# A change to a kernel

A Trainium2 kernel in raw Bass. Each change is traced through the code before it is run; then its result is given, and at the end why.

## The inputs

From the reference program:

~~~python
kernel_name = 'mk_flamingo_gated_d1_seqx_r4_9675d2'
~~~

The reference program's inputs, by name, type and shape:

~~~text
x: float32 [4, 1024, 256]
ctx_768: float32 [4, 64, 192]
mask_BxS2_bk0: bool [4, 64]
g_xattn: float32 [1]
g_ffn: float32 [1]
L0_xattn_ln_x_g: float32 [192]
L0_xattn_ln_x_b: float32 [192]
L0_xattn_ln_l_g: float32 [256]
L0_xattn_ln_l_b: float32 [256]
L0_xattn_qn_g: float32 [64]
L0_xattn_kn_g: float32 [64]
L0_xattn_Wq: float32 [256, 256]
L0_xattn_Wkv: float32 [512, 192]
L0_xattn_Wlkv: float32 [512, 256]
L0_xattn_Wo: float32 [256, 256]
L0_xattn_bo: float32 [256]
L0_ffn_w_router: float32 [256, 8]
L0_ffn_w1: float32 [8, 256, 1024]
L0_ffn_b1: float32 [8, 1024]
L0_ffn_w2: float32 [8, 1024, 256]
L0_ffn_b2: float32 [8, 256]
~~~

## The kernel

This version passes the check below. Parts that the changes do not touch are left out, as marked.

~~~python
from contextlib import ExitStack
import concourse.bass as bass
from concourse import mybir
F32 = mybir.dt.float32
F32R = mybir.dt.float32r
BF16 = mybir.dt.bfloat16
I32 = mybir.dt.int32
U8 = mybir.dt.uint8
ALU = mybir.AluOpType
ACT = mybir.ActivationFunctionType
AX = mybir.AxisListType.X
P = 128
def flamingo_gated_layer(nc, x, ctx_768, mask, g_xattn, g_ffn, ln_x_g, ln_x_b, ln_l_g, ln_l_b, qn_g, kn_g,
                         Wq, Wkv, Wlkv, Wo, bo, w_router, w1, b1, w2, b2, out):
    B, S, D = x.shape
    _, SC, DC = ctx_768.shape
    DH = qn_g.shape[0]
    H = Wq.shape[0] // DH
    NE = w_router.shape[1]
    HID = w1.shape[2]
    T = S // P
    NT = T + 1
    EC = D // P
    PAIRS = H // 2
    PC = 3 * P
    HALF = S // 2
    HT = T // 2
    KT = NT
    WINDOWS = PAIRS * B
    UNITS = 2 * KT
    GROUPS = UNITS // 2
# ... lines 32 to 34 left out
    SUMS = 9
    LEAD = 7
    BLOCK = 32
# ... lines 38 to 40 left out
    TM = 256
    MH = TM // P
    NTOK = B * S
    REGION = NTOK + TM
    ROW = D + 2
    HC = HID // P
    NTILES = 2 * NTOK // TM + NE - 1
    routed = nc.dram_tensor("routed", (NE * REGION, ROW), F32).ap()
    total = nc.dram_tensor("total", (NTOK + TM, D), F32).ap()
    persistent = ExitStack()
    with persistent, nc.allow_non_contiguous_dma(reason="columns of parameters, a few bytes each"):
        pad_rows = persistent.enter_context(nc.sbuf_tensor("pad_rows", [P, MH, ROW], F32))
        pad_at = persistent.enter_context(nc.sbuf_tensor("pad_at", [P, NE], I32))
# ... lines 54 to 58 left out
        ident = persistent.enter_context(nc.sbuf_tensor("ident", [P, P], F32))
# ... lines 60 to 63 left out
        K1 = persistent.enter_context(nc.sbuf_tensor("K1", [P, H, S + P], F32R))
# ... lines 65 to 73 left out
        with ExitStack() as ctx:
            def sb(name, shape, dt=F32):
                return ctx.enter_context(nc.sbuf_tensor(name, shape, dt))
            def sem(name):
                return ctx.enter_context(nc.semaphore(name))
            w_hi = sb("w_hi", [P, EC, PAIRS * PC], F32R)
            w_lo = sb("w_lo", [P, EC, PAIRS * PC], F32R)
# ... lines 81 to 87 stand in the diff
            bl = sb("bl", [P, EC])
            gx = sb("gx", [P, 2])
            bx = sb("bx", [P, 2])
# ... lines 91 to 93 left out
            qg_row = sb("qg_row", [P, DH])
            kg_row = sb("kg_row", [P, DH])
# ... lines 96 to 103 stand in the diff
            expert_id = sb("expert_id", [P, NE])
            region0 = sb("region0", [P, NE])
            token_id = sb("token_id", [P, T])
            cr = sb("cr", [SC, DC])
# ... lines 108 to 111 left out
            var_in = sb("var_in", [P, NT])
# ... lines 113 to 115 left out
            xb = sb("xb", [P, 2, T, D])
# ... lines 117 to 127 left out
            ones32 = sb("ones32", [P, DH])
# ... lines 129 to 131 left out
            den = sb("den", [P, 2, HALF])
            den_inv = sb("den_inv", [P, HALF // BLOCK])
            att = sb("att", [P, PAIRS, S])
            yT = sb("yT", [P, EC, S])
# ... lines 136 to 140 left out
            lg = sb("lg", [P, T, NE])
# ... lines 142 to 147 left out
            eq = sb("eq", [P, T, NE])
            cand = sb("cand", [P, T, NE])
# ... lines 150 to 157 stand in the diff
            slot_i = sb("slot_i", [P, 2, T], I32)
            tiles_i = sb("tiles_i", [P, NE], I32)
# ... lines 160 to 177 left out
            psO = [ctx.enter_context(nc.psum_tensor(f"psO{i}", [P, HALF], F32)) for i in range(2)]
# ... lines 179 to 186 left out
            pool_const = sem("pool_const")
            dve_const = sem("dve_const")
# ... lines 189 to 197 left out
            rstd_ready = sem("rstd_ready")
            xn_ready = sem("xn_ready")
# ... lines 200 to 206 stand in the diff
            banks = [psF[0][:], psF[1][:], psS[0][:, 0, :], psS[0][:, 1, :], psS[1][:, 0, :], psS[1][:, 1, :], psO[0][:], psO[1][:]]
            first_banks = (2, 3, 4, 5, 6, 7, 0, 1, 6)
# ... lines 209 to 218 left out
            exp_done = sem("exp_done")
            av_done = sem("av_done")
# ... lines 221 to 227 stand in the diff
            o_done = sem("o_done")
            x2_stored = sem("x2_stored")
# ... lines 230 to 232 left out
            rstd2_ready = sem("rstd2_ready")
            y_ready = sem("y_ready")
# ... lines 235 to 240 stand in the diff
            rank_done = sem("rank_done")
            base_ready = sem("base_ready")
# ... lines 243 to 250 left out
            pads_known = sem("pads_known")
            rows_known = sem("rows_known")
            pads_filled = sem("pads_filled")
# ... lines 254 to 260 stand in the diff
            def tile_at(g):
                c = g + LEAD
                return c if NT <= c < TILES else None
# ... lines 264 to 266 left out
            def mid_uses(w, i):
                b = w // 2
                if w == 0 and i == 6:
                    return [("wo",)]
                if w % 2 == 0 and b >= 1:
                    if i < 4:
                        return [("out", b - 1, i)]
                    if i in (7, 8):
                        return [("turn", b - 1, 2 * (i - 7))]
                if w % 2 == 1 and b + 1 < B and i < 5:
                    return [("norm", b + 1, i)]
# ... lines 278 to 304 stand in the diff
                before[name] = sum(bank_of[other] == k for other in before)
            def bank(name):
                return banks[bank_of[name]]
            def wait_bank_free(pe, name):
                if before[name] > 0:
                    pe.wait_ge(bank_read[bank_of[name]], before[name])
            def wait_bank_read(eng, name):
                eng.wait_ge(bank_read[bank_of[name]], before[name] + 1)
# ... lines 313 to 351 left out
            def _(sp):
# ... lines 353 to 379 left out
                for e in range(NE):
                    at = sp.value_load(pad_at[0:1, e:e + 1], min_val=0, max_val=NE * REGION - TM)
                    sp.dma_start(routed[bass.ds(at, TM)].rearrange("(m p) r -> p m r", p=P), pad_rows[:]).then_inc(pads_filled, 16)
# ... lines 383 to 385 left out
                sp.wait_ge(scattered, B * (32 * T))
                sp.dma_start(xrow, routed[bass.ds(row, TM)].rearrange("(m p) r -> p m r", p=P)).then_inc(x_loaded, 16)
                sp.wait_ge(x2_stored, 16 * B)
                sp.wait_ge(dump_zeroed, 16)
                sp.wait_ge(raw_loaded, 64)
# ... lines 391 to 397 stand in the diff
                                   pattern=[[-1, P]], channel_multiplier=1).then_inc(ident_ready, 1)
# ... lines 399 to 409 stand in the diff
                pool.iota(iota_i[:, 8:16], [[P, 8]], base=0, channel_multiplier=1).then_inc(iota_done, 1)
                pool.iota(tile_i[:], [[1, NTILES]], base=0, channel_multiplier=0).then_inc(iota_done, 1)
                pool.engine_nop().then_inc(zero_ready, 1)
                def norm_root(b):
                    pool.wait_ge(var_ready, b + 1)
                    pool.tensor_tensor(rstd[:], var_in[:], minus_half[:, 0:NT], ALU.pow).then_inc(rstd_ready, 1)
# ... lines 416 to 424 left out
                def scatter(b, first, count):
                    if first == 0:
                        pool.wait_ge(slots_ready, b + 1)
                        pool.wait_ge(y2_ready, 2 * b + 2)
                    for n in range(first, first + count):
                        t, k = divmod(n, 2)
                        pool.indirect_dma_start(routed, bass.IndirectOffsetOnAxis(ap=slot_i[:, k, t:t + 1], axis=0),
                                                rows[k][:, t, :], None,
                                                bounds_check=NE * REGION - 1).then_inc(scattered, 16)
# ... lines 434 to 436 left out
                for g in range(NG):
                    w, i = divmod(g, GROUPS)
                    b = w // 2
# ... lines 440 to 456 stand in the diff
            @block.scalar
            def _(act):
                column = lambda v: v.rearrange("(d a) -> d a", a=1)
                wide = lambda v: v.rearrange("(a d) -> a d", a=1)
                for dst, src in (
                    (qg[0:DH, :], column(qn_g)), (qg[DH:P, :], column(qn_g)),
                    (kg[0:DH, :], column(kn_g)), (kg[DH:P, :], column(kn_g)),
# ... lines 464 to 470 stand in the diff
                    (gx[0:DC - P, 1:2], column(ln_x_g[P:DC])), (bx[0:DC - P, 1:2], column(ln_x_b[P:DC])),
# ... lines 472 to 478 stand in the diff
                    src, dst, _ = list(weight_groups())[n]
                    act.wait_ge(wT_done, n + 1)
                    act.activation(dst, src, ACT.Copy).then_inc(w_hi_ready, 1)
                def output_weights():
                    act.wait_ge(wT_done, CUTS + 1)
                    act.activation(wo[:], bank(("wo",)).rearrange("p (c n) -> p c n", c=EC),
                                   ACT.Copy).then_inc(bank_read[bank_of["wo",]], 1)
# ... lines 486 to 523 left out
                def second_rows(b, part):
                    t = slice(part * HT, part * HT + HT)
                    act.wait_ge(y_ready, b * T + HT * (part + 1))
                    act.activation(rows[1][:, t, 0:D], rows[0][:, t, 0:D], ACT.Copy).then_inc(y2_ready, 1)
# ... lines 528 to 538 left out
                def heads_hi(c):
# ... lines 540 to 543 left out
                    act.activation(k_hi[:, f, cols], k_src, ACT.Copy).then_inc(qk_hi_ready, 1)
                def turned_rows(b, j):
                    name = ("turn", b, j)
                    hb, c = divmod(j, EC)
# ... lines 548 to 553 stand in the diff
                def take_values(k):
                    act.wait_ge(av_done, KT * (k + 1))
                    if k > 0:
                        act.wait_ge(att_ready, k)
                    act.activation(o_sb[:], psO[0][:], ACT.Copy).then_inc(o_taken, 1)
                def probabilities(u):
                    kt, b = u % KT, u // (2 * UNITS)
# ... lines 561 to 587 left out
                for g in range(NG):
                    w, i = divmod(g, GROUPS)
                    b = w // 2
                    if w % 2 == 0 and b >= 1 and i == 8:
# ... lines 592 to 599 stand in the diff
                        take_values(2 * w)
                    if turned_at(g) is not None:
                        heads_hi(turned_at(g))
                    if tile_at(g) is not None:
                        read_projection(tile_at(g))
                    if w % 2 == 1 and b + 1 < B and i < 5:
                        norm_hi(b + 1, i)
                    if g == 6:
                        output_weights()
# ... lines 609 to 626 stand in the diff
                act.wait_ge(raw_loaded, 64)
                for raw, hi, _ in w1_parts + w2_parts:
                    act.activation(hi, raw, ACT.Copy).then_inc(first_hi_ready, 1)
            @block.vector
            def _(dve):
                def norm_stats(b, part):
                    dve.wait_ge(x_half_loaded[part], b * 16 + 16)
                    for t in range(part * HT, part * HT + HT):
                        dve.bn_stats(stats[:, t, :], xr[:, t, :]).then_inc(stat_ready, 1)
                    if part == 1:
                        dve.wait_ge(seq_loaded, b * 32 + 32)
                        dve.bn_stats(stats[0:SC, T, :], cr[:]).then_inc(stat_ready, 1)
                def norm_variance(b):
                    dve.wait_ge(stat_ready, b * NT + NT)
                    if b > 0:
                        dve.wait_ge(xn_ready, b * 3)
                    for t in range(T):
                        dve.bn_aggr(mv[:, t, :], stats[:, t, :])
                    dve.bn_aggr(mv[0:SC, T, :], stats[0:SC, T, :]).then_inc(mv_ready, 1)
                    dve.wait_ge(mv_ready, b + 1)
                    dve.tensor_scalar(var_in[:, 0:T], mv[:, 0:T, 1], 1.0 + EPS, EPS * EPS, ALU.mult, ALU.add)
                    dve.tensor_scalar(var_in[0:SC, T:NT], mv[0:SC, T, 1:2], EPS, None, ALU.add).then_inc(var_ready, 1)
                def norm_offsets(b):
                    dve.wait_ge(rstd_ready, b + 1)
                    dve.scalar_tensor_tensor(out=off[:, 0:T], in0=mv[:, 0:T, 0], scalar=-1.0, in1=rstd[:, 0:T], op0=ALU.mult, op1=ALU.mult)
                    dve.scalar_tensor_tensor(out=off[0:SC, T:NT], in0=mv[0:SC, T, 0:1], scalar=-1.0, in1=rstd[0:SC, T:NT], op0=ALU.mult,
                                             op1=ALU.mult).then_inc(off_ready, 1)
                def second_offsets(b):
                    dve.wait_ge(rstd2_ready, b + 1)
                    dve.scalar_tensor_tensor(out=off2[:], in0=mv2[:, :, 0], scalar=-1.0, in1=rstd2[:], op0=ALU.mult,
                                             op1=ALU.mult).then_inc(off2_ready, 1)
# ... lines 658 to 665 left out
                def mask_to_bias(b):
                    m = mask_bias[:, b % 2:b % 2 + 1]
                    dve.tensor_scalar(m, mask_u8[:], 3e38, -3e38, ALU.mult, ALU.add).then_inc(mask_cut, 1)
                    dve.wait_ge(mask_cut, b + 1)
                    dve.tensor_tensor(m, m, shift[0:SC, :], ALU.min).then_inc(mask_ready, 1)
# ... lines 671 to 679 left out
                def scale_heads(c):
                    p, n, h = (P, slice(0, 2 * P), slice(0, 4)) if c % NT < T else (SC, slice(P, 2 * P), slice(2, 4))
                    heads = h.stop - h.start
                    dve.wait_ge(rr_ready, c + 1)
                    if c >= 2:
                        dve.wait_ge(qkT_done, c - 1)
                    dve.tensor_tensor(
                        qkd[0:p, c % 2, n].rearrange("p (h d) -> p h d", d=DH),
                        bank(("tile", c))[0:p, n].rearrange("p (h d) -> p h d", d=DH),
                        rr[0:p, c % 2, h].unsqueeze(2).to_broadcast([p, heads, DH]), ALU.mult).then_inc(qkd_ready, 1)
# ... lines 690 to 697 left out
                def add_probabilities(u):
# ... lines 699 to 703 left out
                    if k == 1 and j >= 2:
                        dve.wait_ge(sums_done, j - 1)
                    if k > 1:
                        dve.wait_ge(p_added, j * (SUMS - 1) + (k - 1))
                    total = p_sum[0:p, j % 2, :]
                    dve.tensor_tensor(total, p_ring[0:p, (u - 1) % RING, :] if k == 1 else total, p_ring[0:p, u % RING, :],
# ... lines 710 to 718 stand in the diff
                                  den_inv[:].unsqueeze(2).to_broadcast([P, HALF // BLOCK, BLOCK])).then_inc(den_ready, 1)
                    dve.wait_ge(den_ready, k + 1)
                    dve.wait_ge(o_taken, k + 1)
# ... lines 722 to 730 stand in the diff
                        ins = dve.scalar_tensor_tensor(out=xt, in0=bank(name)[:, n * D:(n + 1) * D], scalar=gate[:, 0:1], in1=xt,
                                                       op0=ALU.mult, op1=ALU.add)
                    ins.then_inc(bank_read[bank_of[name]], 1)
                def second_stats(b, q):
                    wait_bank_read(dve, ("out", b, q))
                    for t in (2 * q, 2 * q + 1):
                        dve.bn_stats(st2[:, t, :], xb[:, b % 2, t, :]).then_inc(st2_ready, 1)
# ... lines 738 to 755 left out
                def stepper(b, done):
                    step = [done]
                    def then_step(ins):
                        step[0] += 1
                        ins.then_inc(route, 1)
# ... lines 761 to 770 stand in the diff
                def router_softmax(b):
                    then_step = stepper(b, 2)
                    dve.wait_ge(ez_ready, b + 1)
                    then_step(dve.tensor_reduce(psum_[:], pe_[:], AX, ALU.add))
                    then_step(dve.reciprocal(psum_[:], psum_[:]))
                    then_step(dve.tensor_tensor(prob[:], pe_[:], wide(psum_[:]), ALU.mult))
                def router_largest(b, k):
                    then_step = stepper(b, 5 + 6 * k)
# ... lines 779 to 783 left out
                    then_step(dve.tensor_tensor(hot[:, k], cand[:], wide(pick[:, k, :]), ALU.is_equal))
                    if k == 0:
                        then_step(dve.scalar_tensor_tensor(out=prob2[:], in0=hot[:, 0], scalar=-2.0, in1=prob[:], op0=ALU.mult,
# ... lines 787 to 793 stand in the diff
                        ins = dve.tensor_scalar(rows[k][:, :, D + 1:D + 2].rearrange("p t a -> p (t a)"), top[:, k, :], gate[:, 1:2],
                                                None, ALU.mult)
                    then_step(ins)
                    dve.tensor_scalar(token_id[:], token_id[:], float(S), None, ALU.add)
                def router_slots(b):
# ... lines 799 to 818 stand in the diff
                norm_variance(0)
                dve.wait_ge(iota_done, 3)
# ... lines 821 to 826 stand in the diff
                dve.scalar_tensor_tensor(out=gqk[:], in0=qg[:], scalar=SCALE, in1=kg[:], op0=ALU.mult,
                                         op1=ALU.mult).then_inc(dve_const, 1)
                dve.wait_ge(dve_const, 2)
                dve.tensor_reduce(shift[:], qg_row[:], AX, ALU.max, apply_absolute_value=True).then_inc(dve_const, 1)
                dve.wait_ge(dve_const, 4)
                dve.tensor_scalar(shift[:], shift[:], -SCALE * DH, SAFE, ALU.mult, ALU.add).then_inc(dve_const, 1)
                dve.wait_ge(dve_const, 5)
# ... lines 834 to 837 left out
                def weight_lo(n):
                    src, hi, lo = list(weight_groups())[n]
                    dve.wait_ge(w_hi_ready, n + 1)
                    dve.tensor_tensor(lo, src, hi.bitcast(F32), ALU.subtract).then_inc(w_ready, 1)
                for n in range(4):
                    weight_lo(n)
# ... lines 844 to 853 stand in the diff
                mask_to_bias(0)
# ... lines 855 to 866 left out
                for g in range(NG):
# ... lines 868 to 922 stand in the diff
                for q in range(4):
                    residual(B - 1, q)
                    second_stats(B - 1, q)
# ... lines 926 to 935 left out
                def then_plan(ins):
                    plan_step[0] += 1
                    ins.then_inc(plan_ready, 1)
# ... lines 939 to 947 stand in the diff
                then_plan(dve.tensor_copy(ends[:, 0:1], tiles[:, 0:1]))
                for e in range(1, NE):
                    then_plan(dve.tensor_tensor(ends[:, e:e + 1], ends[:, e - 1:e], tiles[:, e:e + 1], ALU.add))
# ... lines 951 to 967 left out
            def _(pe):
# ... lines 969 to 985 left out
                def turn_output_weights():
# ... lines 987 to 992 left out
                def passes(o, parts):
                    for n, (l, r) in enumerate(parts):
                        ins = pe.matmul(o, l, r, start=(n == 0), stop=(n == len(parts) - 1))
                    return ins
                def turn_norm(b, i):
# ... lines 998 to 1030 left out
                def turn_heads(c):
                    p, first = (P, 0) if c % NT < T else (SC, 1)
# ... lines 1033 to 1036 left out
                def turn_rows(b, j):
# ... lines 1038 to 1040 left out
                    pe.wait_ge(y_ready, b * T + HT * (hb + 1))
# ... lines 1042 to 1044 left out
                def logits(b):
                    name = ("logits", b)
# ... lines 1047 to 1071 stand in the diff
                    n, kt = divmod(k, KT)
                    f = w % 2
# ... lines 1074 to 1087 left out
                def values(u):
                    w, k = divmod(u, UNITS)
                    kt = k % KT
# ... lines 1091 to 1101 left out
                def sums(u):
                    j, kt = u // SUMS, u % KT
# ... lines 1104 to 1119 stand in the diff
                        turn_heads(turned_at(g))
                    if tile_at(g) is not None:
                        project(tile_at(g))
# ... lines 1123 to 1166 left out
def experts_phase(nc, plan, pad_rows, ident, xrow, x_loaded, raw, cut_weights, parts, w1, b1, w2, b2, routed, total, out):
    NE, D, HID = w1.shape
    EC, HC = D // P, HID // P
    MH, ROW = pad_rows.shape[1:]
    TM = MH * P
    REGION = routed.shape[0] // NE
    NTOK = REGION - TM
# ... lines 1174 to 1179 left out
    with ExitStack() as ctx:
        def sb(name, shape, dt=F32):
            return ctx.enter_context(nc.sbuf_tensor(name, shape, dt))
        def sem(name):
            return ctx.enter_context(nc.semaphore(name))
# ... lines 1185 to 1228 left out
        def _(sp):
# ... lines 1230 to 1240 left out
            half = NTOK // 2
# ... lines 1242 to 1276 left out
        def _(act):
# ... lines 1278 to 1310 left out
            half = NTOK // 2
            act.dma_start(out.rearrange("b s d -> (b s) d")[half:NTOK], total[half:NTOK]).then_inc(out_stored, 16)
        @block.vector
        def _(dve):
# ... lines 1315 to 1327 left out
            def results(t):
                for m in range(MH):
                    dve.wait_ge(y_done, t * MH + (m + 1))
                    ins = dve.tensor_tensor(y1[:, m, :], psY[m][:, 0:D], b2_row[:], ALU.add)
# ... lines 1332 to 1373 left out
        def _(pe):
            pe.sem_inc(xT_done, 1)
            def turn(t):
# ... lines 1377 to 1435 left out
~~~

## The check

Each version is built for the chip and then run in the instruction-level simulator with its race detector on. The run must end, and the outputs must be finite and agree with the reference within bounds. A version can fail by a data race, a semaphore race, a deadlock, NaN or inf, wrong values, a read of memory that it has not written, or a refusal by the build. The simulator fills memory that was never written with NaN and refuses most reads of bytes that still belong to an earlier tile. The race detector takes semaphore waits and drains, with what follows from them, as order. Queue order serves between TensorE's matmuls and transposes, except in the row-tile case below; on another engine it does not order a compute instruction's write after an earlier compute instruction's read, whatever the distance. It also counts as data races, when nothing orders them, two engines on one PSUM bank and 32-partition quadrant, reads included; two matmuls from different row tiles of one tiling mode into one bank and quadrant; and two Pool instructions in which different Q7 cores both read or both write the same 16 partitions, the cores being counted from each operand's start partition. A wait on an engine's compute instruction covers its earlier compute instructions. Most reads of SBUF or PSUM bytes last written under another tensor's name are refused, padding included.

## Change 1, to the kernel above

~~~diff
--- before.py
+++ after.py
@@ -81,7 +81,7 @@
             wo = sb("wo", [P, EC, D])
             wc_hi = sb("wc_hi", [P, 2, 512], F32R)
             wc_lo = sb("wc_lo", [P, 2, 512], F32R)
-            router = sb("router", [P, EC, NE])
+            router = sb("router", [P, EC, BLOCK])
             tri = sb("tri", [P, P], BF16)
             ones = sb("ones", [P, P], BF16)
             gl = sb("gl", [P, EC])
@@ -96,8 +96,7 @@
             gate_raw = sb("gate_raw", [P, 2])
             gate = sb("gate", [P, 2])
             bo_row = sb("bo_row", [P, D])
-            bo_cut = sb("bo_cut", [2 * BLOCK, D], F32R)
-            bo_pick = sb("bo_pick", [2 * BLOCK, P], F32R)
+            tbo = sb("tbo", [P, D])
             shift = sb("shift", [P, 1])
             minus_half = sb("minus_half", [P, 16])
             iota_i = sb("iota_i", [P, 16], I32)
@@ -150,8 +149,10 @@
             pick = sb("pick", [P, 2, T])
             hot = sb("hot", [P, 2, T, NE])
             prob2 = sb("prob2", [P, T, NE])
-            chosen = sb("chosen", [P, T * NE], BF16)
-            base = sb("base", [P, T + 1, NE])
+            chosen = sb("chosen", [P, (T + 1) * NE], BF16)
+            base = sb("base", [P, NE])
+            count = sb("count", [P, NE])
+            lgT = sb("lgT", [P, 2 * P])
             slot = sb("slot", [P, T, NE])
             slot_hot = sb("slot_hot", [P, 2, T, NE])
             slot_f = sb("slot_f", [P, 2, T])
@@ -200,7 +201,7 @@
             xb_loaded = [sem("xb_even_loaded"), sem("xb_odd_loaded")]
             off_ready = sem("off_ready")
             off2_ready = sem("off2_ready")
-            bo_ready = sem("bo_ready")
+            xb_ready = sem("xb_ready")
             mask_cut = sem("mask_cut")
             mask_ready = sem("mask_ready")
             bank_read = [sem(f"bank{i}_read") for i in range(8)]
@@ -221,7 +222,6 @@
             p_added = sem("p_added")
             sums_done = sem("sums_done")
             o_taken = sem("o_taken")
-            den_taken = sem("den_taken")
             den_step = sem("den_step")
             den_ready = sem("den_ready")
             att_ready = sem("att_ready")
@@ -235,6 +235,7 @@
             y2_ready = sem("y2_ready")
             yT_done = sem("yT_done")
             logits_done = sem("logits_done")
+            lt_done = sem("lt_done")
             route = sem("route")
             ez_ready = sem("ez_ready")
             chosen_ready = sem("chosen_ready")
@@ -254,7 +255,7 @@
             passed = sem("passed")
             NCONST = 10
             NGAIN = 6
-            NPOOL = 19
+            NPOOL = 18
             ROUTE = 19
             CUTS = 6
             block = ctx.enter_context(nc.Block())
@@ -278,27 +279,43 @@
                 return []
             def late_uses(w, i):
                 b = w // 2
-                if w % 2 == 0 and b >= 1:
-                    if i in (7, 8):
-                        return [("turn", b - 1, 2 * (i - 7) + 1)]
-                if w % 2 == 1 and b >= 1 and i == 0:
-                    return [("logits", b - 1)]
-                if w % 2 == 1 and b >= 1 and i == 4:
-                    return [("ranks", b - 1)]
+                if w % 2 == 0 and b >= 1 and i in (7, 8):
+                    return [("turn", b - 1, 2 * (i - 7) + 1)]
+                if w % 2 == 1 and b >= 1:
+                    last = b + 1 == B
+                    if i == (0 if last else 1):
+                        return [("logits", b - 1)]
+                    if i == (1 if last else 2):
+                        return [("lt", b - 1)]
+                    if i == (4 if last else 6):
+                        return [("ranks", b - 1)]
                 return []
-            tail_uses = [("out", B - 1, q) for q in range(4)] + [("turn", B - 1, j) for j in range(4)] + [("logits", B - 1), ("ranks", B - 1)]
+            tail_uses = ([("out", B - 1, q) for q in range(4)] + [("turn", B - 1, j) for j in range(4)]
+                         + [("logits", B - 1), ("lt", B - 1), ("ranks", B - 1)])
+            tail_banks = (0, 1, 2, 3, 4, 5, 2, 3, 0, 1, 0)
+            def summed_at(g):
+                if g % GROUPS == 5:
+                    return 2 * (g // GROUPS)
+                return 2 * (g // GROUPS) - 1 if g % GROUPS == 0 and g > 0 else None
             def bank_uses():
                 for i in range(5):
                     yield i % 2, ("norm", 0, i)
                 for c in range(NT):
                     yield first_banks[c], ("tile", c)
                 for g in range(NG):
+                    w, i = divmod(g, GROUPS)
                     if tile_at(g) is not None:
                         yield tile_at(g) % 2, ("tile", tile_at(g))
-                    for name in mid_uses(*divmod(g, GROUPS)) + late_uses(*divmod(g, GROUPS)):
+                    for name in mid_uses(w, i):
                         yield g % 2, name
-                for n, name in enumerate(tail_uses):
-                    yield n % 2, name
+                    if summed_at(g) is not None:
+                        yield 7, ("sums", summed_at(g))
+                    for name in late_uses(w, i):
+                        apart = name[0] == "turn" or name[0] == "lt" and name[1] + 2 < B
+                        yield 7 if apart else g % 2, name
+                yield 7, ("sums", 2 * WINDOWS - 1)
+                for k, name in zip(tail_banks, tail_uses):
+                    yield k, name
             bank_of, before = {}, {}
             for k, name in bank_uses():
                 bank_of[name] = k
@@ -391,7 +408,7 @@
             @block.gpsimd
             def _(pool):
                 for a, value in ((gx, 0.0), (bx, 0.0), (ident, 0.0), (tri, 1.0), (ones, 1.0), (minus_half, -0.5), (pad_rows, 0.0),
-                                 (var_in, 1.0), (base, 0.0)):
+                                 (var_in, 1.0), (router, 0.0), (chosen, 0.0)):
                     pool.memset(a[:], value).then_inc(pool_const, 1)
                 pool.wait_ge(pool_const, 4)
                 pool.affine_select(out=ident[:], in_=ident[:], compare_op=ALU.not_equal, fill=1.0, base=0,
@@ -399,11 +416,9 @@
                 pool.affine_select(out=tri[:], in_=tri[:], compare_op=ALU.is_gt, fill=0.0, base=0,
                                    pattern=[[1, P]], channel_multiplier=-1).then_inc(ident_ready, 1)
                 for a, value in ((wst_c[:, :, DC:2 * P], 0.0), (cn[:, DC:2 * P], 0.0), (lc_hi[:, :, SC:P], 0.0), (lc_lo[:, :, SC:P], 0.0),
-                                 (K1[:, :, S + SC:S + P], 0.0), (ones32[:], 1.0), (bo_pick[:], 0.0)):
+                                 (K1[:, :, S + SC:S + P], 0.0), (ones32[:], 1.0)):
                     pool.memset(a if a.dtype == F32 else a.bitcast(F32), value).then_inc(pool_const, 1)
-                pool.wait_ge(pool_const, NPOOL - 3)
-                for r in (0, BLOCK):
-                    pool.memset(bo_pick[r:r + 1, :].bitcast(F32), 1.0).then_inc(pool_const, 1)
+                pool.wait_ge(pool_const, NPOOL - 1)
                 pool.memset(V[SC:P, T:2 * KT:KT, :], 0.0).then_inc(pool_const, 1)
                 pool.wait_ge(pool_const, NPOOL)
                 pool.iota(iota_i[:, 0:8], [[1, 8]], base=0, channel_multiplier=0).then_inc(iota_done, 1)
@@ -440,17 +455,20 @@
                     if tile_at(g) is not None:
                         head_roots(tile_at(g))
                     if w % 2 == 0:
-                        if b + 1 < B and i == (4 if b == 0 else 1):
-                            norm_root(b + 1)
+                        if b == 0 and i == 4:
+                            norm_root(1)
                         if b >= 1 and i == 5:
                             second_root(b - 1)
-                        if b >= 2 and i < 5:
-                            scatter(b - 2, 6 + 2 * i, 2)
-                    else:
-                        if b >= 1 and i >= 6:
-                            each = 4 if b == B - 1 else 2
-                            scatter(b - 1, (i - 6) * each, each)
-                scatter(B - 2, 12, 4)
+                        if b >= 2 and i < 6:
+                            scatter(b - 2, 4 + 2 * i, 2)
+                    elif b >= 1:
+                        if b + 1 == B:
+                            if i >= 5:
+                                scatter(b - 1, (i - 5) * 4, 4)
+                        elif i >= 7:
+                            scatter(b - 1, (i - 7) * 2, 2)
+                    if w % 2 == 1 and i == 8 and b + 2 < B:
+                        norm_root(b + 2)
                 second_root(B - 1)
                 scatter(B - 1, 0, 2 * T)
                 pool.wait_ge(scattered, B * (32 * T))
@@ -464,7 +482,7 @@
                     (qg_row[:], wide(qn_g).to_broadcast([P, DH])), (kg_row[:], wide(kn_g).to_broadcast([P, DH])),
                 ):
                     act.dma_start(dst, src).then_inc(gains_loaded, 16)
-                act.wait_ge(pool_const, 2)
+                act.wait_ge(pool_const, 9)
                 for dst, src in (
                     (gl[:], ln_l_g.rearrange("(c p) -> p c", p=P)), (bl[:], ln_l_b.rearrange("(c p) -> p c", p=P)),
                     (gx[:, 0:1], column(ln_x_g[0:P])), (bx[:, 0:1], column(ln_x_b[0:P])),
@@ -472,7 +490,7 @@
                     (gate_raw[:, 0:1], wide(g_xattn).to_broadcast([P, 1])),
                     (gate_raw[:, 1:2], wide(g_ffn).to_broadcast([P, 1])),
                     (bo_row[:], wide(bo).to_broadcast([P, D])),
-                    (router[:], w_router.rearrange("(c p) e -> p c e", p=P)),
+                    (router[:, :, 0:NE], w_router.rearrange("(c p) e -> p c e", p=P)),
                 ):
                     act.dma_start(dst, src).then_inc(consts_loaded, 16)
                 def weight_hi(n):
@@ -548,6 +566,10 @@
                     act.wait_ge(yT_done, b * 4 + (j + 1))
                     act.activation(yT[:, c, hb * HALF:(hb + 1) * HALF], bank(name)[:],
                                    ACT.Copy).then_inc(bank_read[bank_of[name]], 1)
+                def take_logits(b):
+                    name = ("logits", b)
+                    act.wait_ge(logits_done, b + 1)
+                    act.activation(lgT[:], bank(name)[:, 0:2 * P], ACT.Copy).then_inc(bank_read[bank_of[name]], 1)
                 def router_exp(b):
                     act.wait_ge(route, b * ROUTE + 2)
                     act.activation(pe_[:], lz[:], ACT.Exp).then_inc(ez_ready, 1)
@@ -592,8 +614,9 @@
                         turned_rows(b - 1, 1)
                     if w % 2 == 1 and b >= 1 and i == 0:
                         turned_rows(b - 1, 3)
-                    if w % 2 == 1 and b >= 1 and i == 2:
-                        router_exp(b - 1)
+                    last = b + 1 == B
+                    if w % 2 == 1 and b >= 1 and i == (1 if last else 2):
+                        take_logits(b - 1)
                     for u in (2 * g, 2 * g + 1):
                         probabilities(u)
                     if i == 5:
@@ -609,18 +632,23 @@
                     if i == 0 and w >= 1:
                         take_values(2 * w - 1)
                     if w % 2 == 0 and b + 1 < B:
-                        first = 5 if b == 0 else 2
+                        first = 5 if b == 0 else 1
                         if first <= i < first + 4:
                             norm_rows(b + 1, 2 * (i - first), 2)
                     if w % 2 == 0 and b >= 1 and i in (6, 7):
                         normed_rows(b - 1, i - 6)
-                    if w % 2 == 1 and b >= 1 and i in (4, 5):
-                        second_rows(b - 1, i - 4)
+                    if w % 2 == 1 and b >= 1:
+                        if i == (2 if last else 3):
+                            router_exp(b - 1)
+                        first = 3 if last else 5
+                        if i in (first, first + 1):
+                            second_rows(b - 1, i - first)
                     if w % 2 == 0 and b >= 1 and i in (7, 8):
                         turned_rows(b - 1, 2 * (i - 7))
                 take_values(2 * WINDOWS - 1)
                 for j in range(4):
                     turned_rows(B - 1, j)
+                take_logits(B - 1)
                 router_exp(B - 1)
                 for part in range(2):
                     second_rows(B - 1, part)
@@ -710,9 +738,9 @@
                                       ALU.add).then_inc(p_added, 1)
                 def quotients(k):
                     b, pair, n = k // 4, k // 2 % 2, k % 2
-                    dve.wait_ge(sums_done, (k + 1) * KT // SUMS)
-                    dve.transpose(den[:, 0, :], psO[1][:]).then_inc(den_taken, 1)
-                    dve.wait_ge(den_taken, k + 1)
+                    dve.wait_ge(sums_done, k + 1)
+                    dve.transpose(den[:, 0, :], psO[1][:]).then_inc(bank_read[7], 1)
+                    wait_bank_read(dve, ("sums", k))
                     dve.reciprocal(den_inv[:], den[:, 0, 0:HALF:BLOCK]).then_inc(den_step, 1)
                     dve.wait_ge(den_step, k + 1)
                     dve.transpose(den[:, 1, :].rearrange("p (k j) -> p k j", j=BLOCK),
@@ -722,9 +750,16 @@
                     if b > 0 and pair == 0 and n == 0:
                         dve.wait_ge(o_done, b * 4)
                     dve.tensor_tensor(att[:, pair, n * HALF:(n + 1) * HALF], o_sb[:], den[:, 1, :], ALU.mult).then_inc(att_ready, 1)
+                def residual_base(b, half):
+                    dve.wait_ge(xb_loaded[b % 2], b // 2 * 16 + 16)
+                    if b == 0 and half == 0:
+                        dve.wait_ge(dve_const, 7)
+                    t = slice(half * HT, (half + 1) * HT)
+                    dve.tensor_tensor(xb[:, b % 2, t, :], xb[:, b % 2, t, :], tbo[:].unsqueeze(1).to_broadcast([P, HT, D]),
+                                      ALU.add).then_inc(xb_ready, 1)
                 def residual(b, q):
                     name = ("out", b, q)
-                    dve.wait_ge(xb_loaded[b % 2], b // 2 * 16 + 16)
+                    dve.wait_ge(xb_ready, b * 2 + q // 2 + 1)
                     dve.wait_ge(o_done, b * 4 + (q + 1))
                     for n in range(2):
                         xt = xb[:, b % 2, 2 * q + n, :]
@@ -761,10 +796,12 @@
                         dve.wait_ge(route, b * ROUTE + step[0])
                     return then_step
                 def router_logits(b):
-                    name = ("logits", b)
+                    name = ("lt", b)
                     then_step = stepper(b, 0)
-                    dve.wait_ge(logits_done, b + 1)
-                    dve.tensor_copy(lg[:], bank(name)[:, 0:T * NE].rearrange("p (t e) -> p t e", t=T)).then_inc(bank_read[bank_of[name]], 1)
+                    dve.wait_ge(lt_done, b + 1)
+                    dve.tensor_copy(lg[:].rearrange("p (j h) e -> p j h e", h=2),
+                                    bank(name)[:, 0:2 * P].rearrange("p (h j e) -> p j h e", h=2, e=BLOCK)[:, :, :, 0:NE]
+                                    ).then_inc(bank_read[bank_of[name]], 1)
                     wait_bank_read(dve, name)
                     then_step(dve.tensor_reduce(lmax[:], lg[:], AX, ALU.max))
                     then_step(dve.tensor_tensor(lz[:], lg[:], wide(lmax[:]), ALU.subtract))
@@ -787,7 +824,7 @@
                                                            op1=ALU.add))
                 def router_rows(b):
                     then_step = stepper(b, 16)
-                    dve.tensor_tensor(chosen[:].rearrange("p (t e) -> p t e", t=T), hot[:, 0], hot[:, 1],
+                    dve.tensor_tensor(chosen[:, 0:T * NE].rearrange("p (t e) -> p t e", t=T), hot[:, 0], hot[:, 1],
                                       ALU.add).then_inc(chosen_ready, 1)
                     for k in range(2):
                         dve.tensor_scalar(rows[k][:, :, D:D + 1].rearrange("p t a -> p (t a)"), token_id[:], 0.0, None, ALU.add)
@@ -799,20 +836,14 @@
                     name = ("ranks", b)
                     then_step = stepper(b, 17)
                     dve.wait_ge(rank_done, b + 1)
-                    for t in range(T):
-                        dve.tensor_tensor(base[:, t + 1, :], base[:, t, :], bank(name)[:, D + t * NE:D + (t + 1) * NE],
-                                          ALU.add).then_inc(base_ready, 1)
-                        dve.wait_ge(base_ready, b * (T + 2) + (t + 1))
-                    dve.tensor_tensor(slot[:], bank(name)[:, 0:T * NE].rearrange("p (t e) -> p t e", t=T), base[:, 0:T, :],
+                    then_step(dve.tensor_tensor(slot[:], bank(name)[:, 0:T * NE].rearrange("p (t e) -> p t e", t=T),
+                                                base[:].unsqueeze(1).to_broadcast([P, T, NE]), ALU.add))
+                    dve.tensor_tensor(base[:], base[:], bank(name)[:, T * NE:(T + 1) * NE],
                                       ALU.add).then_inc(bank_read[bank_of[name]], 1)
-                    wait_bank_read(dve, name)
-                    then_step(dve.tensor_tensor(slot[:], slot[:], region0[:].unsqueeze(1).to_broadcast([P, T, NE]), ALU.add))
                     then_step(dve.tensor_tensor(slot_hot[:], hot[:], slot[:].unsqueeze(1).to_broadcast([P, 2, T, NE]), ALU.mult))
                     dve.tensor_reduce(slot_f[:], slot_hot[:], AX, ALU.add).then_inc(base_ready, 1)
-                    dve.wait_ge(base_ready, b * (T + 2) + T + 1)
-                    dve.tensor_copy(base[:, 0, :], base[:, T, :]).then_inc(base_ready, 1)
+                    dve.wait_ge(base_ready, b + 1)
                     dve.tensor_copy(slot_i[:], slot_f[:]).then_inc(slots_ready, 1)
-                    dve.wait_ge(base_ready, b * (T + 2) + T + 2)
                 norm_stats(0, 0)
                 norm_stats(0, 1)
                 dve.wait_ge(pool_const, NPOOL)
@@ -821,6 +852,7 @@
                 dve.tensor_copy(expert_id[:], iota_i[:, 0:8])
                 dve.tensor_copy(token_id[:], iota_i[:, 8:16])
                 dve.tensor_copy(tile_id[:], tile_i[:])
+                dve.tensor_scalar(base[:], iota_i[:, 0:8], float(REGION), None, ALU.mult)
                 dve.tensor_scalar(region0[:], iota_i[:, 0:8], float(REGION), None, ALU.mult).then_inc(dve_const, 1)
                 dve.wait_ge(gains_loaded, 16 * NGAIN)
                 dve.tensor_tensor(qg_row[:], qg_row[:], kg_row[:], ALU.mult).then_inc(dve_const, 1)
@@ -844,10 +876,7 @@
                 for i in range(4):
                     norm_lo(0, i)
                 dve.wait_ge(gate_ready, 1)
-                dve.tensor_copy(bo_cut[:], bo_row[0:2 * BLOCK, :]).then_inc(dve_const, 1)
-                dve.wait_ge(dve_const, 7)
-                dve.tensor_tensor(bo_cut[BLOCK:2 * BLOCK, :], bo_row[BLOCK:2 * BLOCK, :], bo_cut[BLOCK:2 * BLOCK, :].bitcast(F32),
-                                  ALU.subtract).then_inc(bo_ready, 1)
+                dve.tensor_scalar(tbo[:], bo_row[:], gate[:, 0:1], None, ALU.mult).then_inc(dve_const, 1)
                 dve.wait_ge(zero_ready, 1)
                 dve.tensor_scalar(pad_rows[:, :, D:D + 1].rearrange("p m a -> p (m a)"), iota_i[:, 8:8 + MH],
                                   float(NTOK), None, ALU.add).then_inc(dve_const, 1)
@@ -868,55 +897,65 @@
                     w, i = divmod(g, GROUPS)
                     b = w // 2
                     even, past, more = w % 2 == 0, b >= 1, b + 1 < B
+                    last = b + 1 == B
+                    if not even and past and i == (5 if last else 7):
+                        router_slots(b - 1)
+                    if not even and past and last and i == 3:
+                        router_softmax(b - 1)
+                    if not even and past and last and i == 4:
+                        router_largest(b - 1, 1)
+                        router_rows(b - 1)
                     if g >= 1:
                         add_probabilities(2 * g - 2)
-                    if even and past and i == 6:
-                        second_offsets(b - 1)
-                    if even and more and i == (5 if b == 0 else 2):
-                        norm_offsets(b + 1)
-                    if not even and past and i == 1:
+                    if not even and past and i == (2 if last else 3):
                         router_logits(b - 1)
-                    if not even and past and i == 5:
-                        router_slots(b - 1)
                     if turned_at(g) is not None:
                         heads_lo(turned_at(g))
                     if tile_at(g) is not None:
                         mean_squares(tile_at(g))
                     if g >= 1:
                         add_probabilities(2 * g - 1)
-                    if even and past and i < 4:
-                        residual(b - 1, i)
+                    if tile_at(g) is not None:
+                        scale_heads(tile_at(g))
                     if not even and more and i < 5:
                         norm_lo(b + 1, i)
-                    if tile_at(g) is not None:
-                        scale_heads(tile_at(g))
+                    if even and past and i == 6:
+                        second_offsets(b - 1)
+                    if even and more and i == (5 if b == 0 else 0):
+                        norm_offsets(b + 1)
                     if i == 1 and w >= 1:
                         quotients(2 * w - 1)
                     if i == 6:
                         quotients(2 * w)
                     if even and past:
+                        if i < 4:
+                            residual(b - 1, i)
                         if 2 <= i < 6:
                             second_stats(b - 1, i - 2)
                         if i == 5:
                             second_variance(b - 1)
-                    if even and more:
-                        if i == 0 and b >= 1:
-                            norm_variance(b + 1)
-                        if i == 7:
-                            mask_to_bias(b + 1)
+                    if even and i in (7, 8):
+                        residual_base(b, i - 7)
+                    if even and more and i == 7:
+                        mask_to_bias(b + 1)
                     if w == 0 and i in (1, 2):
                         norm_stats(1, i - 1)
                     if w == 0 and i == 3:
                         norm_variance(1)
-                    if not even and past:
-                        if i == 2:
+                    if not even and b + 2 < B:
+                        if i in ((2, 3) if b == 0 else (0, 2)):
+                            norm_stats(b + 2, i - 2 if b == 0 else i // 2)
+                        if i == 8:
+                            norm_variance(b + 2)
+                    if not even and past and last and i == 3:
+                        router_largest(b - 1, 0)
+                    if not even and past and not last:
+                        if i == 4:
                             router_softmax(b - 1)
-                        if i in (3, 4):
-                            router_largest(b - 1, i - 3)
-                        if i == 4:
+                            router_largest(b - 1, 0)
+                        if i == 5:
+                            router_largest(b - 1, 1)
                             router_rows(b - 1)
-                    if not even and b + 2 < B and i in (7, 8):
-                        norm_stats(b + 2, i - 7)
                 for u in (2 * NG - 2, 2 * NG - 1):
                     add_probabilities(u)
                 quotients(2 * WINDOWS - 1)
@@ -939,9 +978,10 @@
                     dve.wait_ge(plan_ready, plan_step[0])
                 wide_t = lambda a: a.unsqueeze(1).to_broadcast([P, NTILES, NE])
                 wide_e = lambda a: a.unsqueeze(2).to_broadcast([P, NTILES, NE])
-                count = base[:, 0, :]
-                dve.tensor_tensor(pad_at[:], count, region0[:], ALU.add).then_inc(pads_known, 1)
-                then_plan(dve.tensor_scalar(tiles_i[:], count, float(TM - 1), None, ALU.add))
+                wait_bank_read(dve, ("ranks", B - 1))
+                dve.tensor_copy(pad_at[:], base[:]).then_inc(pads_known, 1)
+                then_plan(dve.tensor_tensor(count[:], base[:], region0[:], ALU.subtract))
+                then_plan(dve.tensor_scalar(tiles_i[:], count[:], float(TM - 1), None, ALU.add))
                 then_plan(dve.tensor_scalar(tiles_i[:], tiles_i[:], TM.bit_length() - 1, None, ALU.arith_shift_right))
                 then_plan(dve.tensor_scalar(tiles[:], tiles_i[:], 1.0, None, ALU.max))
                 dve.tensor_scalar(jump[:], tiles[:], -float(TM), float(REGION), ALU.mult, ALU.add)
@@ -1047,25 +1087,35 @@
                     wait_bank_free(pe, name)
                     for j in range(4):
                         wait_bank_read(pe, ("turn", b, j))
-                    for t in range(T):
-                        ins = passes(bank(name)[:, t * NE:(t + 1) * NE], [(yT[:, c, t * P:(t + 1) * P], router[:, c, :]) for c in range(EC)])
+                    for c in range(EC):
+                        for j in range(4):
+                            ins = pe.matmul(bank(name)[j * BLOCK:(j + 1) * BLOCK, 0:2 * P], router[:, c, :],
+                                            yT[:, c, j * 2 * P:(j + 1) * 2 * P], start=(c == 0), stop=(c == EC - 1))
                     ins.then_inc(logits_done, 1)
+                def turn_logits(b):
+                    name = ("lt", b)
+                    wait_bank_free(pe, name)
+                    wait_bank_read(pe, ("logits", b))
+                    for h in range(2):
+                        ins = pe.transpose(bank(name)[:, h * P:(h + 1) * P], lgT[:, h * P:(h + 1) * P], ident[:])
+                    ins.then_inc(lt_done, 1)
                 def ranks(b):
                     name = ("ranks", b)
                     wait_bank_free(pe, name)
                     pe.wait_ge(chosen_ready, b + 1)
-                    pe.matmul(bank(name)[:, 0:T * NE], tri[:], chosen[:], start=True, stop=True)
-                    pe.matmul(bank(name)[:, D:D + T * NE], ones[:], chosen[:], start=True, stop=True).then_inc(rank_done, 1)
+                    pe.matmul(bank(name)[:, 0:(T + 1) * NE], tri[:], chosen[:], start=True, stop=False)
+                    for t in range(T):
+                        behind = bank(name)[:, (t + 1) * NE:(T + 1) * NE].rearrange("p (t e) -> p t e", e=NE)
+                        ins = pe.matmul(behind, ones[:], chosen[:, t * NE:(t + 1) * NE].unsqueeze(1).to_broadcast([P, T - t, NE]),
+                                        start=False, stop=(t == T - 1))
+                    ins.then_inc(rank_done, 1)
                 def project_out(b, q):
                     name = ("out", b, q)
                     wait_bank_free(pe, name)
                     pe.wait_ge(att_ready, b * 4 + (3 if q < 2 else 4))
-                    if b == 0 and q == 0:
-                        pe.wait_ge(bo_ready, 1)
                     for n in range(2):
                         t = 2 * q + n
-                        ins = passes(bank(name)[:, n * D:(n + 1) * D], [(att[:, c, t * P:(t + 1) * P], wo[:, c, :]) for c in range(EC)]
-                                     + [(bo_pick[:], bo_cut[:])])
+                        ins = passes(bank(name)[:, n * D:(n + 1) * D], [(att[:, c, t * P:(t + 1) * P], wo[:, c, :]) for c in range(EC)])
                     ins.then_inc(o_done, 1)
                 def scores(u):
                     w, k = divmod(u, UNITS)
@@ -1104,16 +1154,14 @@
                     if u % SUMS < SUMS - 1:
                         return
                     pe.wait_ge(p_added, (j + 1) * (SUMS - 1))
-                    if j == 0:
-                        wait_bank_read(pe, ("tile", 5))
-                    if kt == SUMS - 1 and j > 0:
-                        pe.wait_ge(den_taken, u // KT)
+                    wait_bank_free(pe, ("sums", j))
                     for odd in range(2):
                         ins = pe.matmul(psO[1][odd * DH:(odd + 1) * DH, :], ones32[:], p_sum[:, j % 2, odd * HALF:(odd + 1) * HALF],
                                         start=(kt == SUMS - 1), stop=(kt == KT - 1))
                     ins.then_inc(sums_done, 1)
                 def use(name):
-                    kind = {"wo": turn_output_weights, "norm": turn_norm, "out": project_out, "turn": turn_rows, "logits": logits, "ranks": ranks}[name[0]]
+                    kind = {"wo": turn_output_weights, "norm": turn_norm, "out": project_out, "turn": turn_rows, "logits": logits, "lt": turn_logits,
+                            "ranks": ranks}[name[0]]
                     kind(*name[1:])
                 def tile_steps(g):
                     if turned_at(g) is not None:
~~~

### Trace

1. The hunks in order.
 - Buffers: `router` widens to `[P, EC, BLOCK]`; `bo_cut` and `bo_pick` become `tbo`; `chosen` gains a block of NE columns; `base` shrinks to `[P, NE]`; `count` and `lgT` are new.
 - Semaphores: `bo_ready` becomes `xb_ready`, `den_taken` goes, `lt_done` comes; NPOOL goes from 19 to 18.
 - Bank plan: uses `lt` and `sums` are added, with bank 7 shared by `sums`, `turn` and some `lt`; the tail gets `tail_banks`.
 - Pool: the first memset list swaps `base` for `router` and `chosen`; the second drops `bo_pick`; the two single-row memsets go; the wait becomes `NPOOL - 1`; roots and scatters move.
 - Activation: waits for `pool_const` 9, loads `router[:, :, 0:NE]`, gains `take_logits`; the row copies move.
 - Vector: `quotients` counts on `bank_read[7]`; `residual_base` is new; `router_logits` reads `lt`; `router_slots` keeps `base` as an absolute slot; the plan subtracts `region0`; the loop is reordered.
 - Tensor: `logits` goes into four column tiles, `turn_logits` is new, `ranks` becomes one accumulating group, `project_out` loses the bias pass, and `sums` waits by bank.

2. Are the new names legal and placed? `router` as stationary operand is 128 x 32 and `yT[:, c, j*2*P:(j+1)*2*P]` is 128 x 256 columns. The outputs start at partitions 0, 32, 64 and 96, the column tile starts that the Trainium skill allows. The row group is the full 128 in each, so these are different column tiles, not row tiles. 256 fp32 is 1 KiB, inside one bank. Each of the four groups opens with `start=(c == 0)` in its own quadrant, and the zero region is per bank and quadrant, so none clears another's bits. Growth per partition is small (`lgT` and `tbo` 1 KiB each, against `bo_cut` and `bo_pick` removed).

3. `ranks` has one `start=True` over (T+1)*NE columns, then T matmuls with `start=False` onto columns t+1 and later. The first sets the bits on every later target column, so these add. With T = 8 (from `iota_i[:, 0:8]`/`[8:16]` copied to NE and T wide tiles) the columns are 72. The last block of `chosen` is read by the first matmul and never written by Vector; the memset of `chosen` in Pool's first list gives it zeros. That is a first-write dependence on Pool's constants having run.

4. `base` starts as e*REGION by `dve.tensor_scalar(base[:], iota_i[:, 0:8], ...)`. The counts come from columns T*NE on, where strictly-before ranks are zero and all T blocks of totals add. Then `slot` uses `base` before `base` is advanced. The write of `base` follows a read of it in the previous Vector instruction, and `then_step` waits on `route` there, so it is ordered. ROUTE stays 19: steps 18 and 19 remain two in `router_slots`.

5. The bank plan: bank 7 first holds ("tile", 5), since `first_banks[5]` is 7; ("sums", 0) comes after it with `before` 1, the same condition as the removed `wait_bank_read(pe, ("tile", 5))`. `zip(tail_banks, tail_uses)` pairs 11 banks with 4 + 4 + 3 uses. `quotients` increments `bank_read[7]` after its transpose reads `psO[1]`, which replaces `den_taken`. Removing `bo_ready` from `project_out` removes its only consumer's operand too.

6. Now the Pool constants, whose count changed on several lines. Do the increments of `pool_const` match NPOOL? In the passing version the first list is `gx`, `bx`, `ident`, `tri`, `ones`, `minus_half`, `pad_rows`, `var_in`, `base`: 9. The second is `wst_c`, `cn`, `lc_hi`, `lc_lo`, `K1`, `ones32`, `bo_pick`: 7. The sum is 16, and the wait was `NPOOL - 3` = 16. The two rows bring 18, the memset of `V` 19 = NPOOL. Everything agrees, and all increments are Pool's own.

7. In the new version the first list is `gx`, `bx`, `ident`, `tri`, `ones`, `minus_half`, `pad_rows`, `var_in`, `router`, `chosen`: 10. The second is `wst_c`, `cn`, `lc_hi`, `lc_lo`, `K1`, `ones32`: 6. The sum is 16. The next line is `pool.wait_ge(pool_const, NPOOL - 1)`, which is 18 - 1 = 17. The only further increment printed is the memset of `V`, and it stands behind that wait on the same queue. The wait is one short.

8. Could an increment elsewhere supply the missing one? The two hunks and the printed line between them (`pattern=[[-1, P]], ...then_inc(ident_ready, 1)`) cover this part of Pool without a gap, and the affine selects count on `ident_ready`. The old totals close exactly, 16 and 19, on the printed increments. A hidden increment from another engine would have let the old wait of 16 pass before the last memset, a mixing of increments that the race detector would count. Nothing in the diff adds one. The arithmetic fits a drop of two where three increments went and one came: 19 - 2 - 1 - 1 + 1 = 16 before `V`'s own share is counted, that is, `base` out, two in (net +1), `bo_pick` out (-1), two rows out (-2), giving 17 in all, not 18.

9. What follows: Pool holds at 17 with the semaphore at 16 for ever. `iota`, `zero_ready` and `norm_root(0)` never issue. Vector stops at `dve.wait_ge(pool_const, NPOOL)`, 18. Activation's wait of 9 does pass, since `router` is the ninth memset, but `rstd_ready` never comes and the later chain stops with it. This holds on every schedule.

10. The remaining new order, briefly. `residual_base` waits for `xb_loaded` and `dve_const` 7; `residual` then waits `xb_ready` at b*2 + q//2 + 1, which is 1 for q = 0 and 2 for q = 2, matching two increments per sequence. `router` is memset before the DMA into its first NE columns, ordered by the wait of 9. `lgT` is rewritten by Activation for sequence b+1 after the transposes of b; the chain through `lt_done`, the router and later uses runs long past it. None of these is reached before step 7.

11. Weighed: no operand refusal was found, and no race precedes the constants. The certain fault is Pool waiting for 17 increments when 16 precede it on the only engine that makes them. The forecast is that the kernel hangs at start-up, with Pool and Vector stuck on `pool_const`.

Verdict before the run: it deadlocks (chance of passing: 3 in 100).

### Result

The version deadlocked.

~~~text
DeadlockException: Deadlock detected!
simulate(): machine quiescent with 21 timeline(s) still parked — deadlock:
  core 0 I-2239: parked on SemWait { wait: SyncWait { sync_type: semaphore, id: 108, ant_name: Some("pool_const"), wait_mode: sem_ge_imm, wait_value: Some(18), wait_reg: None }, receive_overhead_ns: 11 }
  core 0 I-263: parked on SemWait { wait: SyncWait { sync_type: semaphore, id: 108, ant_name: Some("pool_const"), wait_mode: sem_ge_imm, wait_value: Some(17), wait_reg: None }, receive_overhead_ns: 35 }
  core 0 I-3986: parked on SemWait { wait: SyncWait { sync_type: semaphore, id: 108, ant_name: Some("pool_const"), wait_mode: sem_ge_imm, wait_value: Some(18), wait_reg: None }, receive_overhead_ns: 12 }
[cut]
~~~

## Trying a fix

Step 7 found this: `I-263` is parked on `pool_const` at 17, Pool's `NPOOL - 1`, while two timelines wait for 18; the message is cut. `NPOOL = 18` is one high. The constant is the place to mend, since every printed total derives from it.

~~~diff
--- before.py
+++ after.py
@@ -256,5 +256,5 @@
             NCONST = 10
             NGAIN = 6
-            NPOOL = 18
+            NPOOL = 17
             ROUTE = 19
             CUTS = 6
~~~

With 17, Pool waits for 16, which its ten and six memsets supply, and the memset of `V` brings the total that Vector and the others wait for. Activation's 9 still covers `router`. The risk is a second fault behind the hang: the new bank order, the moved scatters over `slot_i`, or a hidden wait with its own number. The printed counts of `route`, `dve_const` and `bank_read` close, so passing is more likely. Chance of passing: 84 in 100.

The patched version passed the check.

The run confirms that the count was the only fault this check sees; the patched version was not run on a chip. The patch cures the hang and gives up nothing. The try's "every printed total derives from it" is too wide: the waits for 4 and 9 are literals. Its "hidden wait" is a guess at left-out lines, and its counts of `dve_const` and `bank_read` rest partly on such lines. The message does show two timelines that wait for 18, of which the printed code that can be reached gives only Vector's.

## Why change 1 failed

A `wait_ge` passes only when the increments made add up to its value, and an increment queued behind the wait on the same engine cannot serve it. The code's own count gives this. Before the change `NPOOL - 3` was 16, with 9 + 7 increments ahead of it. After it `NPOOL - 1` is 17, with 10 + 6 ahead of it, and the seventeenth is the memset of `V` behind the wait. A chip would hang likewise, as the Trainium skill lists unsatisfiable semaphore waits among causes of hangs; not run there.

The trace in hindsight. Step 7 decided it. Step 8's bookkeeping is false in part: "three increments went and one came" should be four gone (`base`, `bo_pick`, two rows) and two come; and "19 - 2 - 1 - 1 + 1 = 16 before `V`'s own share" is wrong, as 19 already includes `V` and two came in, so 17 in all with `V`, as that step's end says. Its argument from the race detector is too wide as well: a hidden increment ordered after the increments that the wait counted would not race, so a clean run before the change does not rule one out. The message does: the semaphore never reached 17. Step 10's "None of these is reached before step 7" is false for the `router` load: step 9 itself has Activation's wait of 9 pass.

To carry over. When a change adds or removes memsets that increment a counted semaphore, recount the increments that can come before each wait on that semaphore, whether its value is a literal or derived from a constant. An increment that stands behind the wait on the same queue does not count towards it.
